# A change to a kernel

A Trainium2 kernel in raw Bass. Each change is traced through the code before it is run; then its result is given, and at the end why.

## The inputs

From the reference program:

~~~python
kernel_name = 'mk_decoder_preln_d2_seqx_r4_e7abf7'
~~~

The reference program's inputs, by name, type and shape:

~~~text
x: float32 [4, 512, 512]
ctx_1024: float32 [4, 512, 256]
L0_attn_in_proj_w: float32 [2048, 512]
L0_attn_conv_w: float32 [1024, 4]
L0_attn_conv_b: float32 [1024]
L0_attn_x_proj_w: float32 [160, 1024]
L0_attn_dt_ln_w: float32 [128]
L0_attn_B_ln_w: float32 [16]
L0_attn_C_ln_w: float32 [16]
L0_attn_dt_proj_w: float32 [1024, 128]
L0_attn_dt_bias: float32 [1024]
L0_attn_A_log: float32 [1024, 16]
L0_attn_D_skip: float32 [1024]
L0_attn_out_proj_w: float32 [512, 1024]
L0_xattn_Wq: float32 [512, 2048]
L0_xattn_Wk: float32 [256, 2048]
L0_xattn_Wv: float32 [256, 2048]
L0_xattn_Wo: float32 [2048, 512]
L0_xattn_gq: float32 [128]
L0_xattn_gk: float32 [128]
L0_ffn_gate_w: float32 [8, 512]
L0_ffn_W: float32 [512, 512]
L0_ffn_atoms: float32 [64, 4096]
L0_ffn_expert_atom_weights: float32 [8, 64]
L0_ffn_importance: float32 [8, 4096]
L0_ffn_mask_idx: int32 [4096]
L1_attn_Wq: float32 [512, 512]
L1_attn_Wk: float32 [512, 512]
L1_attn_Wv: float32 [512, 512]
L1_attn_Wo: float32 [512, 512]
L1_xattn_Wq: float32 [512, 512]
L1_xattn_bq: float32 [512]
L1_xattn_Wk: float32 [256, 512]
L1_xattn_bk: float32 [512]
L1_xattn_Wv: float32 [256, 512]
L1_xattn_bv: float32 [512]
L1_xattn_Wkv_dca: float32 [256, 1024]
L1_xattn_bkv_dca: float32 [1024]
L1_xattn_qn_w: float32 [32]
L1_xattn_qn_b: float32 [32]
L1_xattn_kn_w: float32 [32]
L1_xattn_kn_b: float32 [32]
L1_xattn_kn_dca_w: float32 [32]
L1_xattn_kn_dca_b: float32 [32]
L1_xattn_Wo: float32 [512, 512]
L1_xattn_bo: float32 [512]
L1_ffn_gate_w: float32 [12, 512]
L1_ffn_w1: float32 [12, 64, 512]
L1_ffn_w2: float32 [12, 512, 64]
L1_ffn_w3: float32 [12, 64, 512]
~~~

## The kernel

This version passes the check below. Parts that the changes do not touch are left out, as marked.

~~~python
import math
from contextlib import ExitStack, contextmanager
import numpy as np
import concourse.bass as bass
from concourse import mybir
F32 = mybir.dt.float32
BF16 = mybir.dt.bfloat16
I32 = mybir.dt.int32
U32 = mybir.dt.uint32
ALU = mybir.AluOpType
ACT = mybir.ActivationFunctionType
AX_X = mybir.AxisListType.X
ABSMAX = bass.bass_isa.ReduceOp.absmax
ds = bass.ds
P = 128
NB = 4
S = 512
H = 512
T = NB * S
# ... lines 20 to 24 left out
def section(nc, *names):
    with ExitStack() as ctx:
        sems = [ctx.enter_context(nc.semaphore(n, num=FIRST_SEM + k)) for k, n in enumerate(names)]
# ... lines 28 to 33 left out
    def after(self, ins):
        ins.then_inc(self.sem, 1)
        self.n += 1
        self.eng.wait_ge(self.sem, self.n)
# ... lines 38 to 43 left out
def rsqrt(dve, own, r, v, t, steps=3):
# ... lines 45 to 48 left out
        own.after(dve.scalar_tensor_tensor(out=t, in0=t, scalar=-0.5, in1=v, op0=ALU.mult, op1=ALU.mult))
        own.after(dve.scalar_tensor_tensor(out=r, in0=t, scalar=1.5, in1=r, op0=ALU.add, op1=ALU.mult))
def constants(nc, ident, identb):
    with section(nc, "const_pool", "const_dve") as (block, s_pool, s_dve):
        @block.gpsimd
        def _(pool):
            pool.memset(ident[:], 0.0).then_inc(s_pool, 1)
            pool.wait_ge(s_pool, 1)
            pool.affine_select(out=ident[:], in_=ident[:], compare_op=ALU.not_equal, fill=1.0, base=0,
                               pattern=[[-1, P]], channel_multiplier=1).then_inc(s_pool, 1)
# ... lines 59 to 62 left out
def norm_all(nc, tag, xa, xT, ident, quant=None, loads=(), rows=None, gate=None, keep=None):
    NT, R = NB * TT, 4
    RX = NT if rows is not None or keep is not None else R
    GR = 1 if quant is not None else 2
    by_act = [t for t in range(NT) if (t % 2 if GR == 1 else t < NT // 2)]
    with ExitStack() as ctx:
# ... lines 69 to 77 left out
        with section(nc, f"nm_lg_{tag}", f"nm_le_{tag}", f"nm_xn_{tag}", f"nm_tr_{tag}", f"nm_own_{tag}", f"nm_rs_{tag}", f"nm_ap_{tag}",
# ... lines 79 to 81 left out
            def _(sp):
# ... lines 83 to 86 left out
                if rows is not None:
                    for t in range(NT):
                        sp.wait_ge(s_xn, t + 1)
                        sp.dma_start(rows[t * P:(t + 1) * P, :], xn[:, t, :]).then_inc(s_row, 16)
                    sp.wait_ge(s_row, 16 * NT)
# ... lines 92 to 96 left out
            def _(dve):
# ... lines 98 to 101 left out
                def rounded(t):
# ... lines 103 to 105 left out
                    dve.tensor_scalar(v, v, MAGIC, MAGIC, ALU.add, ALU.subtract).then_inc(s_xn, 1)
# ... lines 107 to 183 left out
        self.xa, self.xT, self.xn, self.banks, self.ident, self.groups = xa, xT, xn, banks, ident, groups
# ... lines 185 to 188 left out
        self.ring = xn.shape[1]
# ... lines 190 to 219 left out
DIN, RK, NS, KW = 1024, 128, 16, 4
# ... lines 221 to 224 left out
PAD = 4
# ... lines 226 to 229 left out
ST = NSP // P
CELLS = H * H
def mamba(nc, A, x_dram, xa, u, gate, owq, dtq, zero, rmw, soft, sgd, bcd, kv, gqk, ident, identb):
    with ExitStack() as ctx:
        def sb(name, shape, dt, c=ctx):
            return c.enter_context(nc.sbuf_tensor(name, shape, dt))
# ... lines 236 to 265 left out
def entry(nc, A, x_dram, xa, xq, u, gate, owq, dtq, wq, cw, cb, dtb, dsk, a_neg, lnw, mx, mxa, winv, wsc, kk, rmw, zero, ident, identb):
    table, locu, tot = rmw[:3]
    rows = CELLS // 4
    zeros = spread(zero[:], rows // P * NE0 // S)
    NT, R = NB * TT, 4
# ... lines 271 to 278 left out
    with ExitStack() as ctx:
        def sb(name, shape, dt=F32):
            return ctx.enter_context(nc.sbuf_tensor(name, shape, dt))
# ... lines 282 to 307 left out
        with section(nc, *(f"en_w{c}" for c in range(HC)), *(f"en_x{b}" for b in range(NB)), "en_aw", "en_idx", "en_idxb",
# ... lines 309 to 340 left out
            def _(pool):
                pool.memset(zero[:], 0.0).then_inc(s_zero, 1)
                pool.iota(spare[:], pattern=[[0, 1]], base=CELLS, channel_multiplier=1,
                          allow_small_or_imprecise_dtypes=True).then_inc(s_sp, 1)
# ... lines 345 to 348 left out
                pool.affine_select(out=low, in_=eq[:], compare_op=ALU.is_gt, fill=0.0, base=0,
                                   pattern=[[0, ST], [-1, P]], channel_multiplier=1).then_inc(s_low, 1)
# ... lines 351 to 418 left out
            def _(dve):
                own = Order(dve, s_own)
                def quantized(i, n, r, w, out):
# ... lines 422 to 427 left out
                    dve.tensor_scalar(out, n, MAGIC, MAGIC, ALU.add, ALU.subtract).then_inc(s_done, 1)
# ... lines 429 to 469 left out
                dve.tensor_tensor(eq[:], along(idxf[:], P), idxb.rearrange("p (i q) -> p i q", q=P),
                                  ALU.is_equal).then_inc(s_eq, 1)
# ... lines 472 to 526 left out
def add_cells(pool, rmw, s_sum, lo, hi):
    table, locu, tot, old, new, s_gather, s_scatter = rmw
    for k in range(lo, hi):
        if k:
            pool.wait_ge(s_scatter, 16 * k)
        pool.indirect_dma_start(old[:, k % 2, :], None, table,
                                bass.IndirectOffsetOnAxis(ap=locu[:, k:k + 1], axis=0)).then_inc(s_gather, 16)
        pool.wait_ge(s_gather, 16 * (k + 1))
        pool.tensor_tensor(new[:, k % 2, :], old[:, k % 2, :], tot[:, k, :], ALU.add).then_inc(s_sum, 1)
        pool.wait_ge(s_sum, k - lo + 1)
        pool.indirect_dma_start(table, bass.IndirectOffsetOnAxis(ap=locu[:, k:k + 1], axis=0),
                                new[:, k % 2, :], None).then_inc(s_scatter, 16)
def in_proj_conv(nc, A, xa, xq, wq, hs, u, gate, owq, dtq, dwq, xwq, sgd, rmw, cw, cb, mx, mxa, winv, wsc, kk,
# ... lines 540 to 547 left out
    with ExitStack() as ctx:
# ... lines 549 to 559 left out
        with section(nc, "ip_mm", "ip_round", "ip_done", "cv_diag_s", "ip_own", "ip_scaled", "ip_silu", "ip_sg0", "ip_sg1",
# ... lines 561 to 575 left out
            def _(pe):
                for k, (what, i) in enumerate(steps):
# ... lines 578 to 584 left out
                    for b in range(NB):
# ... lines 586 to 590 left out
                        else:
                            first = i * P + (DIN if what == "gate" else 0)
# ... lines 593 to 632 left out
            def _(dve):
# ... lines 634 to 646 left out
                def quantized(i):
# ... lines 648 to 650 left out
                    dve.tensor_scalar(out, n, MAGIC, MAGIC, ALU.add, ALU.subtract).then_inc(s_q, 1)
# ... lines 652 to 667 left out
                for k, (what, i) in enumerate(steps):
# ... lines 669 to 675 left out
                    if what == "hs":
                        to, v = hs[:, i, :, PAD:PAD + S], v.rearrange("p (b s) -> p b s", b=NB)
                    else:
                        to = (gate if what == "gate" else u)[:, i, :]
                    own.after(dve.tensor_scalar(to, v, MAGIC, 127.0, ALU.subtract, ALU.min))
                    dve.tensor_scalar(to, to, -128.0, None, ALU.max).then_inc(s_d, 1)
# ... lines 682 to 685 left out
def x_proj(nc, u, xwq, bct, dtq, lnw, kk, bcd, rmw, identb):
    with ExitStack() as ctx:
        def sb(name, shape, dt):
            return ctx.enter_context(nc.sbuf_tensor(name, shape, dt))
# ... lines 690 to 698 left out
        parts = ((0, RK), (RK, NS), (RK + NS, NS))
        with section(nc, "xp_mm", "xp_cp", "xp_q", "xp_tr", "xp_te", "xp_be", "xp_own", "xp_st", "xp_sum") as (
# ... lines 701 to 705 left out
            def _(sp):
                for b in range(NB):
                    sp.wait_ge(s_be, b + 1)
                    sp.dma_start(bcd[:, b * S:(b + 1) * S], bct[:, b * S:(b + 1) * S]).then_inc(s_st, 16)
                sp.wait_ge(s_st, 16 * NB)
# ... lines 711 to 746 left out
            def _(dve):
                own = Order(dve, s_own)
                for b in range(NB):
# ... lines 750 to 770 left out
                    dve.tensor_scalar(q[:, b % 2], x, MAGIC, None, ALU.subtract).then_inc(s_q, 1)
# ... lines 772 to 781 left out
def softplus(nc, xa, u, dtq, dwq, dtb, kk, soft, bcd, rmw):
    with ExitStack() as ctx:
        def sb(name, shape, dt=F32):
            return ctx.enter_context(nc.sbuf_tensor(name, shape, dt))
# ... lines 786 to 791 left out
        with section(nc, "sf_mm", "sf_rnd", "sf_t", "sf_v", "sf_av", "sf_e", "sf_c", "sf_ln", "sf_dt", "sf_du", "sf_own",
# ... lines 793 to 801 left out
            def _(sp):
                for m in range(2 * NS):
                    sp.dma_start(bc[:, m, :], bcd[m, 0:S].partition_broadcast(P)).then_inc(s_bc, 16)
                for b in range(NB):
                    for i in range(PAIRS):
                        n, k = b * PAIRS + i, b * CT + 2 * i
                        sp.wait_ge(s_dt, n + 1)
                        sp.dma_start(dtd[k:k + 2].rearrange("k p s -> p k s"), two(v, b, i)).then_inc(s_st[b % 2], 16)
                        sp.wait_ge(s_du, n + 1)
                        sp.dma_start(dud[k:k + 2].rearrange("k p s -> p k s"), two(e, b, i)).then_inc(s_st[b % 2], 16)
# ... lines 812 to 827 left out
            def _(act):
                def rounded(b):
                    for i in range(PAIRS):
                        n = b * PAIRS + i
                        act.wait_ge(s_mm, n + 1)
                        if b >= 2 and i == 0:
                            act.wait_ge(s_st[b % 2], 32 * PAIRS * (b // 2))
# ... lines 835 to 857 left out
            def _(dve):
                own = Order(dve, s_own)
                def clamped(b):
                    for i in range(PAIRS):
# ... lines 862 to 864 left out
                        dve.tensor_scalar(x, x, MAGIC, S_DT, ALU.subtract, ALU.mult).then_inc(s_t, 1)
                clamped(0)
                for b in range(NB):
                    for i in range(PAIRS):
# ... lines 869 to 871 left out
                        dve.tensor_tensor(c, two(e, b, i), c, ALU.subtract).then_inc(s_c, 1)
# ... lines 873 to 883 left out
GS = 3
POOL_C = (1, 3, 5)
TILES = NB * CT
DT, SG = 3, 2
def scan(nc, A, xa, u, gate, dsk, a_neg, soft, sgd, bcd, kv, ssk, ident):
# ... lines 889 to 892 left out
    with ExitStack() as ctx:
        def sb(name, shape, dt=F32):
            return ctx.enter_context(nc.sbuf_tensor(name, shape, dt))
# ... lines 896 to 910 left out
        dA = ctx.enter_context(nc.psum_tensor("sc_dA", [P, 2, NG, S], F32))
# ... lines 912 to 922 left out
        with section(nc, "st_dA", "st_dBu", "st_h", "st_g", "st_y", "st_u", "st_yg", "st_yr", "st_yq", "st_gp",
# ... lines 924 to 935 left out
            def _(sp):
# ... lines 937 to 946 left out
                def rows(b, m):
# ... lines 948 to 952 left out
                    for first in (m * NG, NS + m * NG):
                        sp.dma_start(bc[:, first:first + NG, :],
                                     bcd[first:first + NG, b * S:(b + 1) * S].partition_broadcast(P)).then_inc(s_bc[m], 16)
# ... lines 956 to 1139 left out
            def _(dve):
# ... lines 1141 to 1146 left out
                for c in range(N):
# ... lines 1148 to 1153 left out
                    to = g[:, c % GS] if m in POOL_C else dA[:, c % 2]
# ... lines 1155 to 1173 left out
def out_proj(nc, A, x_dram, xa, yq, owq, kk, ssk, rkd, xT, gqk, ident):
    R, GROUPS = 4, (0, 8, 14, 16)
    with ExitStack() as ctx:
        def sb(name, shape, dt):
            return ctx.enter_context(nc.sbuf_tensor(name, shape, dt))
# ... lines 1179 to 1184 left out
        with section(nc, "op_mm", "op_out", "op_own", "op_rk_s", "op_rk_st", "op_g2", *(f"op_x{b}" for b in range(NB)),
                     "nm_rs_c0", "nm_xn_c0", "nm_tr_c0", "nm_cp_c0") as (
                block, s_mm, s_out, s_own, s_rk, s_rkst, s_g2, *sems):
# ... lines 1188 to 1200 left out
            def _(pe):
                for t in range(NB * TT):
                    if t >= 4:
                        pe.wait_ge(s_out, t - 3)
# ... lines 1205 to 1220 left out
            def _(dve):
# ... lines 1222 to 1230 left out
                for t in range(NB * TT):
# ... lines 1232 to 1234 left out
                    dve.scalar_tensor_tensor(out=xa[:, t, :], in0=ps[:, t % 4, :], scalar=kk[:, W_OUT:W_OUT + 1],
                                             in1=xa[:, t, :], op0=ALU.mult, op1=ALU.add).then_inc(s_out, 1)
                    dve.wait_ge(s_out, t + 1)
# ... lines 1238 to 1242 left out
        def sb(name, shape, dt=F32):
            return ctx.enter_context(nc.sbuf_tensor(name, shape, dt))
# ... lines 1245 to 1434 left out
XR, YR, GR = 4, 3, 8
# ... lines 1436 to 1444 left out
def experts0(nc, A, d, spare, rows, parts, xa, ident, held, raw_kv):
    NTT = NB * TT
    NA = 2 * NTT
    TL = 2 * T // P + NE0 - 1
    with ExitStack() as ctx:
        def sb(name, shape, dt=F32):
            return ctx.enter_context(nc.sbuf_tensor(name, shape, dt))
        s_x = [held.enter_context(nc.semaphore(f"e0_x{q}")) for q in range(XR)]
        s_g = [held.enter_context(nc.semaphore(f"e0_g{q}")) for q in range(GR)]
        gw = sb("e0_gw", [P, HC, NE0])
        lps = ctx.enter_context(nc.psum_tensor("e0_lps", [P, S], F32))
# ... lines 1456 to 1470 left out
        yt = sb("e0_yt", [P, YR, H])
        gy = sb("e0_gy", [P, GR, H])
# ... lines 1473 to 1499 left out
        number = sb("e0_number", [P, TL])
        ids = sb("e0_ids", [P, TL], U32)
        cum = ctx.enter_context(nc.psum_tensor("e0_cum", [P, 2, NA * NE0], F32))
        whole = ctx.enter_context(nc.psum_tensor("e0_lst", [P, S], F32))
# ... lines 1504 to 1511 left out
        with section(nc, "nm_rs_a1", "nm_xn_a1", "nm_tr_a1", "nm_cp_a1", "k1_mm", "k1_ev", "k1_c0", "k1_c1", "k1_st0", "k1_st1", "k1_st2", "e0_it", "e0_M", "e0_cum", "e0_df", "e0_e2", "e0_rw", "e0_tei", "e0_low", "e0_lst",
# ... lines 1513 to 1520 left out
            def _(sp):
# ... lines 1522 to 1524 left out
                def following(b):
                    sp.wait_ge(s_kmm, 2 * TT * (b - 1))
                    for to, src in context(b):
                        sp.dma_start(to, src).then_inc(s_c[b % 2], 16)
# ... lines 1529 to 1531 left out
                for i in range(TL):
                    sp.wait_ge(s_ye, i + 1)
                    sp.dma_start(parts[i * P:(i + 1) * P, :], yt[:, i % YR, :]).then_inc(s_st[i % YR], 16)
# ... lines 1535 to 1538 left out
                for q in range(YR):
                    sp.wait_ge(s_st[q], 16 * len(range(q, TL, YR)))
# ... lines 1541 to 1543 left out
            def _(pool):
                own = Order(pool, s_ownp)
                pool.iota(it[:], pattern=[[0, NTT], [1, NE0]], base=0, channel_multiplier=0,
                          allow_small_or_imprecise_dtypes=True)
                pool.iota(slot_f[:], pattern=[[1, P]], base=0, channel_multiplier=0,
                          allow_small_or_imprecise_dtypes=True)
                pool.iota(tile_f[:], pattern=[[1, TL]], base=0, channel_multiplier=0,
                          allow_small_or_imprecise_dtypes=True)
                pool.iota(token[:], pattern=[[0, 2], [P, NTT]], base=0, channel_multiplier=0,
                          allow_small_or_imprecise_dtypes=True)
# ... lines 1554 to 1558 left out
                pool.affine_select(out=tri[:], in_=tri[:], compare_op=ALU.is_ge, fill=-1.0, base=0, pattern=[[1, P]],
                                   channel_multiplier=-1).then_inc(s_it, 1)
# ... lines 1561 to 1567 left out
                pool.wait_ge(s_row, 1)
                for q in range(YR):
                    pool.wait_ge(s_st[q], 16 * len(range(q, TL, YR)))
                for n in range(NA):
                    j, k = divmod(n, 2)
                    if n >= GR:
                        pool.wait_ge(s_out, n - GR + 1)
# ... lines 1575 to 1668 left out
            def _(dve):
# ... lines 1670 to 1675 left out
                for j in range(NTT):
# ... lines 1677 to 1680 left out
                for k in range(2):
                    ins = dve.tensor_tensor(M[:, k * NTT:(k + 1) * NTT, :], it[:], along(tf[:, :, k], NE0), ALU.is_equal)
                ins.then_inc(s_M, 1)
                dve.tensor_tensor(rw[:, 0, :], top[:, :, 1], top[:, :, 0], ALU.subtract).then_inc(s_df, 1)
# ... lines 1685 to 1688 left out
                own.after(dve.tensor_scalar(exi[:], pre[:, :, NA - 1], float(P - 1), None, ALU.add))
# ... lines 1690 to 1692 left out
                own.after(dve.tensor_tensor(ex[:, 2, :], ex[:, 1, :], ex[:, 0, :], ALU.subtract))
                own.after(dve.tensor_scalar(ex[:, 3, :], ex[:, 2, :], float(P), -1.0, ALU.mult, ALU.add))
# ... lines 1695 to 1703 left out
                own.after(dve.tensor_tensor(high[:, :, 1, :], spread(tile_f[:], NA), along(dst[:, 2, :], TL), ALU.is_equal))
# ... lines 1705 to 1707 left out
                for q in range(4):
                    lo, hi = q * NA // 4, (q + 1) * NA // 4
                    dve.tensor_tensor(low[:, lo:hi, :], spread(slot_f[:], hi - lo), along(dst[:, 1, lo:hi], P),
                                      ALU.is_equal).then_inc(s_low, 1)
                own.after(dve.tensor_tensor(te[:], along(tile_f[:], NE0), spread(ex[:, 1, :], TL), ALU.is_ge))
                own.after(dve.tensor_reduce(tef[:], te[:], AX_X, ALU.add))
                own.after(dve.tensor_scalar(tef[:], tef[:], float(NE0 - 1), None, ALU.min))
                dve.tensor_copy(tei[:], tef[:]).then_inc(s_tei, 1)
                dve.wait_ge(s_lst, 1)
                own.after(dve.tensor_reduce(number[:], lst.rearrange("p k i -> p i k"), AX_X, ALU.add))
                dve.tensor_copy(ids[:], number[:]).then_inc(s_ids, 1)
                dve.tensor_copy(row_u[:], dst[:, 0, :]).then_inc(s_row, 1)
# ... lines 1720 to 1729 left out
                for i in range(TL):
# ... lines 1731 to 1733 left out
                    if i >= YR:
                        dve.wait_ge(s_st[i % YR], 16 * (i // YR))
                    dve.tensor_copy(yt[:, i % YR, :], yps[:, i % 2, :]).then_inc(s_ye, 1)
                for n in range(NA):
                    j, k = divmod(n, 2)
                    dve.wait_ge(s_g[n % GR], 16 * (n // GR + 1))
                    if k:
                        dve.wait_ge(s_out, n)
                    dve.scalar_tensor_tensor(out=xa[:, j, :], in0=gy[:, n % GR, :], scalar=rw[:, 2 + k, j:j + 1],
                                             in1=xa[:, j, :], op0=ALU.mult, op1=ALU.add).then_inc(s_out, 1)
                    if k:
                        dve.wait_ge(s_out, n + 1)
# ... lines 1746 to 1749 left out
def attn1(nc, A, xa, d, spare, ident, raw_kv, kn, vn, kst, wqc):
    with ExitStack() as ctx:
        def sb(name, shape, dt=F32):
            return ctx.enter_context(nc.sbuf_tensor(name, shape, dt))
# ... lines 1754 to 1773 left out
        with section(nc, "a1_w", "k1_b", "k1_kd", "k1_vd", "k1_ss", "k1_own", *(f"k1_kl{q}" for q in range(3)), *(f"k1_vl{q}" for q in range(3)),
# ... lines 1775 to 1778 left out
            s_mG, s_G, s_tr, s_low, s_mU, s_U, s_mS, s_bias, s_exp, s_wr, s_mZ, s_Z, s_mV, s_V, s_mY, s_ye, s_own = sems[12:]
            @block.sync
            def _(sp):
# ... lines 1782 to 1794 left out
                for i, (to, src) in enumerate(loads):
                    sp.dma_start(to, src).then_inc(s_w if i < HC else s_b, 16)
# ... lines 1797 to 1811 left out
            def _(pool):
                own = Order(pool, s_kown)
                pool.wait_ge(s_b, 16 * (len(loads) - HC))
                parts = ksq[:].rearrange("p (h d) -> p h d", d=HD)
                def summed(x, to):
                    n = HD // 2
                    while n:
                        out = parts[:, :, 0:n] if n > 1 else to
                        own.after(pool.tensor_tensor(out, x[:, :, 0:n], x[:, :, n:2 * n], ALU.add))
                        x, n = parts, n // 2
                for t in range(KV + HC + 1):
# ... lines 1823 to 1832 left out
                    if t >= KV:
                        pool.tensor_tensor(heads, heads, along(mean[:], HD), ALU.subtract).then_inc(s_kd, 1)
                        pool.wait_ge(s_kd, t + 1)
                        continue
                    own.after(pool.tensor_tensor(heads, heads, along(mean[:], HD), ALU.subtract))
                    pool.tensor_tensor(ksq[:], kb[:, q, :], kb[:, q, :], ALU.mult).then_inc(s_kd, 1)
                    pool.wait_ge(s_kd, t + 1)
                    summed(parts, kst[:, 0, t * NH1:(t + 1) * NH1].unsqueeze(2))
# ... lines 1841 to 1909 left out
            def _(dve):
                own = Order(dve, s_own)
# ... lines 1912 to 1958 left out
        def sb(name, shape, dt=F32, c=ctx):
            return c.enter_context(nc.sbuf_tensor(name, shape, dt))
# ... lines 1961 to 1979 left out
def qkv1(nc, A, wq, bq, bo, wo, aff, xT, kr, kn, vn, kst, kT, v, xa, ident, ctx):
# ... lines 1981 to 1985 left out
    with section(nc, "q1_mm", "q1_ev", "q1_sq", "q1_nrm", "q1_kn", "q1_T", "q1_te", "q1_own", "q1_v", "q1_kl0",
                 "q1_kl1") as (block, s_mm, s_ev, s_sq, s_nrm, s_kn, s_T, s_te, s_own, s_v, s_kl0, s_kl1):
# ... lines 1988 to 2053 left out
        def _(dve):
            own = Order(dve, s_own)
# ... lines 2056 to 2080 left out
def heads1(nc, qT, kT, v, wo, xa, ident, ctx):
# ... lines 2082 to 2108 left out
    with section(nc, "h1_S", "h1_bias", "h1_exp", "h1_rl", "h1_pd", "h1_T", "h1_ea", "h1_O", "h1_Oe", "h1_Y", "h1_ye",
                 "h1_own") as (block, s_S, s_bias, s_exp, s_rl, s_pd, s_T, s_ea, s_O, s_Oe, s_Y, s_ye, s_own):
        @block.tensor
        def _(pe):
            def scores(s):
# ... lines 2114 to 2116 left out
                for i, h in enumerate(heads):
                    rows = slice(h * HD, (h + 1) * HD)
                    ins = pe.matmul(ps[:, 2 * (s % 2) + i, :], qT[rows, g, b * S + j * P:b * S + (j + 1) * P],
                                    kT[rows, b, g, :], start=True, stop=True)
# ... lines 2121 to 2200 left out
        def _(dve):
            own = Order(dve, s_own)
# ... lines 2203 to 2206 left out
            for s in range(N + 2):
                if s < N:
# ... lines 2209 to 2212 left out
                    dve.tensor_tensor(dc[:, q], score(s, MAIN, S), along(sm[:, q, 0, 1, :], DCA), ALU.subtract)
# ... lines 2214 to 2227 left out
                    added(*finished(s - 2), YB)
            for j in range(TT):
                added(NB - 1, j, YB - j % 2 * 4)
NE1, FE, SLOTS = 12, 64, 2
CAP = math.ceil(T / NE1 * 1.25)
# ... lines 2233 to 2240 stand in the diff
    with ExitStack() as ctx:
        def sb(name, shape, dt=F32):
            return ctx.enter_context(nc.sbuf_tensor(name, shape, dt))
        s_x = [held.enter_context(nc.semaphore(f"e1_x{q}")) for q in range(XR1)]
        tokens = out.rearrange("b s c -> (b s) c")
        tiles = out.rearrange("b (j p) c -> p (b j) c", p=P)
        gw = sb("e1_gw", [P, HC, NE1])
        w13 = sb("e1_w13", [P, HC, NE1, 2 * FE])
        w2 = sb("e1_w2", [FE, NE1, H])
        lps = ctx.enter_context(nc.psum_tensor("e1_lps", [P, S], F32))
        with ExitStack() as c2:
            xT = c2.enter_context(nc.sbuf_tensor("e1_xT", [P, HC, T], F32))
            norm_all(nc, "e1", xa, xT, ident, loads=[(w13[:], A["e1_w13"]), (w2[:], A["e1_w2"])],
                     rows=rows, gate=(gw, A["e1_gwT"].rearrange("(c p) e -> p c e", p=P), lps))
        xs = sb("e1_xs", [P, XR1, H])
        xsT = sb("e1_xsT", [P, 2, 2, 2, ROOM])
        bs = sb("e1_bs", [FE, 2, ROOM])
        ab = sb("e1_ab", [FE, 2, ROOM])
        hT = sb("e1_hT", [FE, 2, ROOM])
        yt = sb("e1_yt", [P, YR1, H])
        lg = sb("e1_lg", [P, NTT, NE1])
        ex = sb("e1_ex", [P, NTT, NE1])
        sm = sb("e1_sm", [P, 4, NTT])
        w = sb("e1_w", [P, SLOTS, NTT])
        top = sb("e1_top", [P, NTT, 8])
        ti = sb("e1_ti", [P, NTT, 8], U32)
        tf = sb("e1_tf", [P, NTT, 8])
        it = sb("e1_it", [P, NTT, NE1])
        M = sb("e1_M", [P, NA, NE1])
        tot = sb("e1_tot", [P, NE1, NA])
        pre = sb("e1_pre", [P, NE1, NA])
        keep = sb("e1_keep", [P, NE1, NA])
        pos = sb("e1_pos", [P, NA, NE1])
# ... lines 2274 to 2276 left out
        slot_f = sb("e1_slot_f", [P, HALF])
        token = sb("e1_token", [P, SLOTS, NTT])
        lane = sb("e1_lane", [P, 1])
        dst = sb("e1_dst", [P, 7, SLOTS, NTT])
        pieces = sb("e1_pieces", [P, 3, NA], BF16)
# ... lines 2282 to 2287 stand in the diff
        high = sb("e1_high", [P, NA, 2, TL], BF16)
        pairs = sb("e1_pairs", [P, NA, TL], BF16)
        number = sb("e1_number", [P, TL])
        ids = sb("e1_ids", [P, TL], U32)
        ps = ctx.enter_context(nc.psum_tensor("e1_ps", [P, 7, S], F32))
        cum = ps[:, 5:7, 0:NA * NE1]
        lst = ps[:, 4, 0:2 * TL]
        wls = ps[:, 6, 0:3 * TL]
        def turned_ps(e):
            return ps[:, 2 * (e % 2):2 * (e % 2) + 2, 0:2 * ROOM].rearrange("p a (c t) -> p a c t", c=2)
# ... lines 2298 to 2311 stand in the diff
                pool.iota(it[:], pattern=[[0, NTT], [1, NE1]], base=0, channel_multiplier=0,
                          allow_small_or_imprecise_dtypes=True)
                pool.iota(slot_f[:], pattern=[[1, HALF]], base=0, channel_multiplier=0,
                          allow_small_or_imprecise_dtypes=True)
                pool.iota(tile_f[:], pattern=[[1, TL]], base=0, channel_multiplier=0,
                          allow_small_or_imprecise_dtypes=True)
# ... lines 2318 to 2323 stand in the diff
                pool.memset(keep[:, :, 0:1], 0.0)
                pool.affine_select(out=tri[:], in_=tri[:], compare_op=ALU.is_ge, fill=-1.0, base=0, pattern=[[1, P]],
                                   channel_multiplier=-1).then_inc(s_it, 1)
                pool.wait_ge(s_ids, 1)
                def taken(t):
                    if t >= XR1:
                        pool.wait_ge(s_xT, t - XR1 + 1)
                    pool.indirect_dma_start(xs[:, t % XR1, :], None, rows,
                                            bass.IndirectOffsetOnAxis(ap=ids[:, t:t + 1], axis=0)
                                            ).then_inc(s_x[t % XR1], 16)
# ... lines 2334 to 2341 stand in the diff
                for e in range(NE1):
                    for t in range(2 * e + XR1, 2 * e + XR1 + 2):
                        if t < TL:
                            taken(t)
                    if e:
# ... lines 2347 to 2352 stand in the diff
                pe.wait_ge(s_it, 1)
                pe.wait_ge(s_M, 1)
                pe.matmul(cum[:, 0, :], ones[:], M[:].rearrange("p a e -> p (a e)"), start=True, stop=True)
                pe.matmul(cum[:, 1, :], tri[:], M[:].rearrange("p a e -> p (a e)"), start=True, stop=True).then_inc(s_cum, 1)
                for a in range(NA):
# ... lines 2358 to 2361 left out
                def turned(e):
                    if e >= 2:
                        pe.wait_ge(s_xe, e - 1)
                    for h in range(2):
                        t = 2 * e + h
                        pe.wait_ge(s_x[t % XR1], 16 * (t // XR1 + 1))
                        for c in range(HC):
                            ins = pe.transpose(turned_ps(e)[:, c // 2, c % 2, h * HALF:(h + 1) * HALF],
                                               xs[:, t % XR1, c * P:(c + 1) * P], ident[:])
# ... lines 2371 to 2379 left out
                def outputs(e):
                    pe.wait_ge(s_hT, e + 1)
                    for h in range(2):
                        if e:
                            pe.wait_ge(s_ya if h else s_yd, e)
                        pe.matmul(ps[:, 5 + h, :], hT[:, e % 2, h * HALF:(h + 1) * HALF], w2[:, e, :], start=True,
# ... lines 2386 to 2394 left out
                for e in range(NE1 + 1):
                    if e + 1 < NE1:
                        turned(e + 1)
                    if e < NE1:
# ... lines 2399 to 2402 left out
            def _(act):
                act.wait_ge(s_cen, 1)
                act.activation(ex[:], lg[:], ACT.Exp).then_inc(s_ex, 1)
                for e in range(NE1 + 1):
                    if e < NE1:
# ... lines 2408 to 2412 left out
                        if e >= 2:
                            act.wait_ge(s_y, 2 * (e - 1))
                        act.activation(hT[:, e % 2, :], ab[:, e % 2, :], ACT.Silu).then_inc(s_hT, 1)
                    if e:
                        t = 2 * (e - 1) + 1
# ... lines 2418 to 2423 stand in the diff
            @block.vector
            def _(dve):
                own = Order(dve, s_own)
                own.after(dve.tensor_copy(lg[:].rearrange("p j e -> p (j e)"), lps[:, 0:NTT * NE1]))
                own.after(dve.tensor_reduce(sm[:, 0, :], lg[:], AX_X, ALU.max))
                dve.tensor_tensor(lg[:], lg[:], along(sm[:, 0, :], NE1), ALU.subtract).then_inc(s_cen, 1)
# ... lines 2430 to 2432 left out
                own.after(dve.tensor_tensor(ex[:], ex[:], along(sm[:, 2, :], NE1), ALU.mult))
                for j in range(NTT):
                    ins = dve.max(top[:, j, :], ex[:, j, :])
                own.after(ins)
                for j in range(NTT):
# ... lines 2438 to 2441 left out
                for k in range(SLOTS):
                    ins = dve.tensor_tensor(M[:, k * NTT:(k + 1) * NTT, :], it[:], along(tf[:, :, k], NE1), ALU.is_equal)
# ... lines 2444 to 2446 left out
                own.after(dve.tensor_tensor(w[:], top[:, :, 0:SLOTS].rearrange("p j k -> p k j"),
                                            spread(sm[:, 3, :], SLOTS), ALU.mult))
                dve.wait_ge(s_cum, 1)
                own.after(dve.tensor_copy(tot[:], cum[:, 0, :].rearrange("p (a e) -> p e a", e=NE1)))
                own.after(dve.tensor_tensor_scan(pre[:].rearrange("p e a -> p (e a)"), keep[:].rearrange("p e a -> p (e a)"),
                                                 tot[:].rearrange("p e a -> p (e a)"), 0.0, ALU.mult, ALU.add))
                own.after(dve.tensor_tensor(pos[:], cum[:, 1, :].rearrange("p (a e) -> p a e", e=NE1),
                                            pre[:].rearrange("p e a -> p a e"), ALU.add))
                own.after(dve.tensor_tensor(pos[:], pos[:], M[:], ALU.mult))
                rank, over, half, first, hi, lo, expert = (dst[:, i] for i in range(7))
                own.after(dve.tensor_reduce(rank.rearrange("p k j -> p (k j)"), pos[:], AX_X, ALU.add))
                dve.tensor_copy(expert, tf[:, :, 0:SLOTS].rearrange("p j k -> p k j"))
                dve.tensor_scalar(over, rank, float(CAP), None, ALU.is_gt)
                dve.tensor_scalar(first, rank, -1.0, None, ALU.add)
                own.after(dve.tensor_scalar(half, rank, float(HALF), None, ALU.is_gt))
                dve.scalar_tensor_tensor(out=hi, in0=expert, scalar=2.0, in1=half, op0=ALU.mult, op1=ALU.add)
                own.after(dve.scalar_tensor_tensor(out=lo, in0=half, scalar=-float(HALF), in1=first, op0=ALU.mult,
                                                   op1=ALU.add))
                own.after(dve.scalar_tensor_tensor(out=lo, in0=over, scalar=2.0 * T, in1=lo, op0=ALU.mult, op1=ALU.add))
                hi, lo, group = (x.rearrange("p k j -> p (k j)") for x in (hi, lo, token[:]))
                own.after(dve.tensor_tensor(pairs[:], spread(tile_f[:], NA), along(hi, TL), ALU.is_equal))
                dve.tensor_tensor(high[:, :, 0, :], pairs[:], along(group, TL), ALU.mult)
                own.after(dve.tensor_scalar(high[:, :, 1, :], pairs[:], lane[:], None, ALU.mult))
                for q in range(4):
# ... lines 2471 to 2482 stand in the diff
                own.after(dve.tensor_copy(pieces[:, 1], rest[:, 0]))
                own.after(dve.tensor_tensor(rest[:, 1], rest[:, 0], pieces[:, 1], ALU.subtract))
                own.after(dve.tensor_copy(pieces[:, 2], rest[:, 1]))
                for i in range(3):
                    ins = dve.tensor_tensor(part[:, :, i, :], pairs[:], along(pieces[:, i], TL), ALU.mult)
# ... lines 2488 to 2497 left out
                for e in range(NE1 + 1):
                    if e + 1 < NE1:
                        turned(e + 1)
                    if e < NE1:
                        dve.wait_ge(s_bs, e + 1)
                        if e >= 2:
                            dve.wait_ge(s_hT, e - 1)
                        dve.tensor_tensor(ab[:, e % 2, :], hidden_ps(e)[0:FE, :], bs[:, e % 2, :], ALU.mult).then_inc(s_ab, 1)
                    if e:
                        t = 2 * (e - 1)
# ... lines 2508 to 2514 stand in the diff
    rows = nc.dram_tensor("token_rows", (T, H), F32, kind="Internal").ap()
    soft = tuple(nc.dram_tensor(n, (NB * CT, P, S), F32, kind="Internal").ap() for n in ("scan_dt", "scan_dtu"))
    keys = nc.dram_tensor("cross_keys", (XH * NB, P, S), F32, kind="Internal").ap()
    values = nc.dram_tensor("cross_values", (XH * NB, P, TT, XD), F32, kind="Internal").ap()
    rkd = nc.dram_tensor("cross_rk", (XH * NB, S), F32, kind="Internal").ap()
    sgd = nc.dram_tensor("scan_gate", (CT, P, T), F32, kind="Internal").ap()
    bcd = nc.dram_tensor("scan_bc", (2 * NS, T), BF16, kind="Internal").ap()
# ... lines 2522 to 2525 left out
    parts = nc.dram_tensor("expert_rows", ((2 * T // P + NE0 - 1) * P, H), F32, kind="Internal").ap()
    with ExitStack() as ctx:
        ident = ctx.enter_context(nc.sbuf_tensor("ident", [P, P], F32))
        identb = ctx.enter_context(nc.sbuf_tensor("identb", [P, P], BF16))
        constants(nc, ident, identb)
        locu = ctx.enter_context(nc.sbuf_tensor("locu", [P, ST], U32))
# ... lines 2532 to 2538 left out
        xa = ctx.enter_context(nc.sbuf_tensor("xa", [P, NB * TT, H], F32))
        with ExitStack() as c1:
            u = c1.enter_context(nc.sbuf_tensor("u", [P, CT, T], BF16))
            gqk = c1.enter_context(nc.sbuf_tensor("c0_gqk", [P, 1], F32))
            spare = first_columns(u)
            with ExitStack() as c2:
                gate = c2.enter_context(nc.sbuf_tensor("gate", [P, CT, T], BF16))
                owq = c2.enter_context(nc.sbuf_tensor("owq", [P, CT, H], BF16))
                dtq = c2.enter_context(nc.sbuf_tensor("dtq", [P, T], BF16))
                zero = c2.enter_context(nc.sbuf_tensor("zero", [P, S], F32))
                mamba(nc, A, x_dram, xa, u, gate, owq, dtq, zero, rmw, soft, sgd, bcd, (keys, values, rkd), gqk, ident,
                      identb)
            d = c1.enter_context(nc.sbuf_tensor("e0_d", [P, HC, NE0, H], F32))
            cross0(nc, A, xa, spare, gqk, ident, table, d, keys, values, rkd)
            experts0(nc, A, d, spare, rows, parts, xa, ident, ctx, raw_kv)
# ... lines 2554 to 2560 stand in the diff
    d = {"x": i["x"]}
    for n in ("in_proj_w", "x_proj_w", "dt_proj_w", "out_proj_w"):
        d[n + "T"] = c(i["L0_attn_" + n].T)
    for n in ("conv_b", "dt_bias", "D_skip"):
        d[n] = c(i["L0_attn_" + n].reshape(CT, P).T)
# ... lines 2566 to 2568 left out
    d["gqk"] = np.stack([i["L0_xattn_gq"], i["L0_xattn_gk"]], axis=1)
    d["ctxT"] = c(i["ctx_1024"].reshape(T, CC).T)
    d["c0_wq"] = c(i["L0_xattn_Wq"].reshape(HC, P, XH, XD).transpose(2, 1, 0, 3))
    kv = np.stack([i["L0_xattn_Wk"].reshape(KC, P, XH, XD), i["L0_xattn_Wv"].reshape(KC, P, XH, XD)], axis=3)
# ... lines 2573 to 2576 left out
    d["importanceT"] = c(i["L0_ffn_importance"].T)
    d["mask_idx"] = i["L0_ffn_mask_idx"]
    d["mask_idxT"] = c(i["L0_ffn_mask_idx"].reshape(ST, P).T)
    d["e0_gwT"] = c(i["L0_ffn_gate_w"].T)
    d["e0_wT"] = c(i["L0_ffn_W"].T)
    for n in ("q", "k", "o"):
        d["a1_w" + n] = i["L1_attn_W" + n]
    d["a1_wvT"] = c(i["L1_attn_Wv"].T)
# ... lines 2585 to 2587 left out
    k, v = apart(np.concatenate([i["L1_xattn_Wk"], i["L1_xattn_Wv"]], axis=-1))
    kd, vd = i["L1_xattn_Wkv_dca"][:, :H], i["L1_xattn_Wkv_dca"][:, H:]
    d["c1_wkv"] = c(np.stack([k, v, kd, vd]).reshape(4, KC, P, H).transpose(2, 0, 1, 3))
    last = d["ctxT"].reshape(KC, P, NB, S)[:, :, :, S - P:].transpose(2, 1, 0, 3)
# ... lines 2592 to 2598 left out
    d["c1_aff"] = c(np.stack([np.tile(i["L1_xattn_" + n], HG) for n in ("qn_w", "qn_b", "kn_w", "kn_b", "kn_dca_w",
                                                                        "kn_dca_b")], axis=1))
    d["e1_gwT"] = c(i["L1_ffn_gate_w"].T)
    w13 = np.concatenate([i["L1_ffn_w1"], i["L1_ffn_w3"]], axis=1)
    d["e1_w13"] = c(w13.reshape(NE1, 2 * FE, HC, P).transpose(3, 2, 0, 1))
    d["e1_w2"] = c(i["L1_ffn_w2"].transpose(2, 0, 1))
    return d
def kernel(**inputs):
# ... lines 2607 to 2609 left out
    arrays, A = {}, {}
    for name, a in _laid_out(inputs).items():
        arrays[f"in_{name}_dram"] = a
        A[name] = nc.dram_tensor(f"in_{name}_dram", a.shape, mybir.dt.from_np(a.dtype), kind="ExternalInput").ap()
    out = nc.dram_tensor("out_0_dram", (NB, S, H), F32, kind="ExternalOutput").ap()
# ... lines 2615 to 2617 left out
~~~

## The check

Each version is built for the chip and then run in the instruction-level simulator with its race detector on. The run must end, and the outputs must be finite and agree with the reference within bounds. A version can fail by a data race, a semaphore race, a deadlock, NaN or inf, wrong values, a read of memory that it has not written, or a refusal by the build. The simulator fills memory that was never written with NaN and refuses most reads of bytes that still belong to an earlier tile.

## Change 1, to the kernel above

~~~diff
--- before.py
+++ after.py
@@ -2233,8 +2233,9 @@
 HALF = P
 ROOM = 2 * HALF
 NTT = NB * TT
-XR1, YR1 = 6, 4
-def experts1(nc, A, rows, xa, out, ident, held):
+XR1, YR1 = 6, 8
+LAST_TWO = NTT - 2
+def experts1(nc, A, rows, parts, xa, out, ident, held):
     NA = SLOTS * NTT
     TL = 2 * NE1
     assert CAP <= ROOM
@@ -2282,6 +2283,11 @@
         rest = sb("e1_rest", [P, 2, NA])
         part = sb("e1_part", [P, NA, 3, TL], BF16)
         wl = sb("e1_wl", [P, TL])
+        spill = sb("e1_spill", [P, TL])
+        own_row = sb("e1_own_row", [P, SLOTS, 2])
+        own_u = sb("e1_own_u", [P, SLOTS, 2], U32)
+        own_w = sb("e1_own_w", [P, SLOTS, 2])
+        gy = sb("e1_gy", [P, SLOTS, 2, H])
         unused = sb("e1_unused", [P, TL])
         to = sb("e1_to", [P, TL], U32)
         low = sb("e1_low", [P, NA, HALF], BF16)
@@ -2298,14 +2304,22 @@
         def hidden_ps(e):
             return lps[:, 0:ROOM] if e % 2 else ps[:, 4, 0:ROOM]
         with section(nc, "e1_it", "e1_cen", "e1_exs", "e1_M", "e1_cum", "e1_low", "e1_lst", "e1_ids", "e1_part", "e1_wls", "e1_wl", "e1_xT", "e1_xe",
-                     "e1_h", "e1_bs", "e1_ab", "e1_hT", "e1_y", "e1_ya", "e1_yd", "e1_sum", "e1_out", "e1_own", "e1_ownp") as (
+                     "e1_h", "e1_bs", "e1_ab", "e1_hT", "e1_y", "e1_ya", "e1_yd", "e1_sum", "e1_out", "e1_row", "e1_get",
+                     "e1_cmb", "e1_own", "e1_ownp", *(f"e1_st{q}" for q in range(YR1))) as (
                 block, s_it, s_cen, s_ex, s_M, s_cum, s_low, s_lst, s_ids, s_part, s_wls, s_wl, s_xT, s_xe, s_h, s_bs, s_ab, s_hT, s_y, s_ya,
-                s_yd, s_sum, s_out, s_own, s_ownp):
+                s_yd, s_sum, s_out, s_row, s_get, s_cmb, s_own, s_ownp, *s_st):
             @block.sync
             def _(sp):
                 for j in range(NTT):
                     sp.dma_start(tiles[:, j, :], xa[:, j, :]).then_inc(s_out, 16)
-                sp.wait_ge(s_out, 16 * NTT)
+                for t in range(TL):
+                    sp.wait_ge(s_ya if t % 2 else s_yd, t // 2 + 1)
+                    sp.dma_start(parts[t * HALF:(t + 1) * HALF, :], yt[:, t % YR1, :]).then_inc(s_st[t % YR1], 16)
+                sp.wait_ge(s_sum, 32 * NE1)
+                for i in range(2):
+                    sp.wait_ge(s_cmb, SLOTS * (i + 1))
+                    sp.dma_start(tiles[:, LAST_TWO + i, :], xa[:, LAST_TWO + i, :]).then_inc(s_out, 16)
+                sp.wait_ge(s_out, 16 * (NTT + 2))
             @block.gpsimd
             def _(pool):
                 own = Order(pool, s_ownp)
@@ -2318,6 +2332,8 @@
                 pool.iota(token[:], pattern=[[0, SLOTS], [P, NTT]], base=0, channel_multiplier=0,
                           allow_small_or_imprecise_dtypes=True)
                 pool.iota(lane[:], pattern=[[0, 1]], base=1, channel_multiplier=1, allow_small_or_imprecise_dtypes=True)
+                pool.iota(spill[:], pattern=[[0, NE1], [P, 2]], base=T - 2 * P, channel_multiplier=1,
+                          allow_small_or_imprecise_dtypes=True)
                 pool.memset(ones[:], 1.0)
                 pool.memset(tri[:], 0.0)
                 own.after(pool.memset(keep[:], 1.0))
@@ -2334,8 +2350,7 @@
                 def given(t):
                     pool.wait_ge(s_ya if t % 2 else s_yd, t // 2 + 1)
                     pool.indirect_dma_start(tokens, bass.IndirectOffsetOnAxis(ap=to[:, t:t + 1], axis=0),
-                                            yt[:, t % YR1, :], None, bounds_check=T - 1, oob_is_err=False,
-                                            compute_op=ALU.add).then_inc(s_sum, 16)
+                                            yt[:, t % YR1, :], None, compute_op=ALU.add).then_inc(s_sum, 16)
                 for t in range(XR1):
                     taken(t)
                 pool.wait_ge(s_out, 16 * NTT)
@@ -2347,6 +2362,14 @@
                         pool.wait_ge(s_sum, 32 * e)
                     for t in (2 * e, 2 * e + 1):
                         given(t)
+                pool.wait_ge(s_row, 1)
+                for q in range(YR1):
+                    pool.wait_ge(s_st[q], 16 * len(range(q, TL, YR1)))
+                for i in range(2):
+                    for k in range(SLOTS):
+                        pool.indirect_dma_start(gy[:, k, i, :], None, parts,
+                                                bass.IndirectOffsetOnAxis(ap=own_u[:, k, i:i + 1], axis=0)
+                                                ).then_inc(s_get, 16)
                 pool.wait_ge(s_sum, 32 * NE1)
             @block.tensor
             def _(pe):
@@ -2418,6 +2441,7 @@
                         act.wait_ge(s_y, t + 1)
                         if t >= YR1:
                             act.wait_ge(s_sum, 32 * ((t - YR1) // 2 + 1))
+                            act.wait_ge(s_st[t % YR1], 16 * (t // YR1))
                         if e == 1:
                             act.wait_ge(s_wl, 1)
                         act.activation(yt[:, t % YR1, :], ps[:, 6, :], ACT.Copy, scale=wl[:, t:t + 1]).then_inc(s_ya, 1)
@@ -2471,12 +2495,21 @@
                     a, z = q * NA // 4, (q + 1) * NA // 4
                     dve.tensor_tensor(low[:, a:z, :], spread(slot_f[:], z - a), along(lo[:, a:z], HALF),
                                       ALU.is_equal).then_inc(s_low, 1)
+                dve.scalar_tensor_tensor(out=own_row[:], in0=expert[:, :, LAST_TWO:], scalar=float(ROOM),
+                                         in1=first[:, :, LAST_TWO:], op0=ALU.mult, op1=ALU.add)
+                own.after(dve.tensor_scalar(own_w[:], over[:, :, LAST_TWO:], -1.0, 1.0, ALU.mult, ALU.add))
+                own.after(dve.tensor_tensor(own_row[:], own_row[:], own_w[:], ALU.mult))
+                dve.tensor_copy(own_u[:], own_row[:]).then_inc(s_row, 1)
                 dve.wait_ge(s_lst, 1)
                 own.after(dve.tensor_reduce(number[:], lst.rearrange("p (k i) -> p i k", k=2), AX_X, ALU.add))
-                dve.tensor_scalar(unused[:], number[:], 0.0, float(T), ALU.is_equal, ALU.mult)
                 own.after(dve.tensor_scalar(number[:], number[:], 1.0, None, ALU.subtract))
                 dve.tensor_scalar(ids[:], number[:], 0.0, None, ALU.max).then_inc(s_ids, 1)
-                dve.scalar_tensor_tensor(out=to[:], in0=unused[:], scalar=1.0 + 1.0 / T, in1=number[:], op0=ALU.mult, op1=ALU.add)
+                own.after(dve.tensor_scalar(unused[:], number[:], 0.0, float(T), ALU.is_lt, ALU.mult))
+                own.after(dve.tensor_tensor(number[:], number[:], unused[:], ALU.add))
+                dve.tensor_scalar(unused[:], number[:], float(T - 2 * P), None, ALU.is_ge)
+                own.after(dve.tensor_tensor(spill[:], spill[:], number[:], ALU.subtract))
+                own.after(dve.tensor_tensor(spill[:], spill[:], unused[:], ALU.mult))
+                dve.tensor_tensor(to[:], spill[:], number[:], ALU.add)
                 whole = w[:].rearrange("p k j -> p (k j)")
                 own.after(dve.tensor_copy(pieces[:, 0], whole))
                 own.after(dve.tensor_tensor(rest[:, 0], whole, pieces[:, 0], ALU.subtract))
@@ -2508,7 +2541,17 @@
                         dve.wait_ge(s_y, t + 1)
                         if t >= YR1:
                             dve.wait_ge(s_sum, 32 * ((t - YR1) // 2 + 1))
+                            dve.wait_ge(s_st[t % YR1], 16 * (t // YR1))
                         dve.tensor_scalar(yt[:, t % YR1, :], ps[:, 5, :], wl[:, t:t + 1], None, ALU.mult).then_inc(s_yd, 1)
+                dve.wait_ge(s_out, 16 * NTT)
+                dve.wait_ge(s_get, 16 * SLOTS * 2)
+                for i in range(2):
+                    for k in range(SLOTS):
+                        if k:
+                            dve.wait_ge(s_cmb, i * SLOTS + k)
+                        x = xa[:, LAST_TWO + i, :]
+                        dve.scalar_tensor_tensor(out=x, in0=gy[:, k, i, :], scalar=own_w[:, k, i:i + 1], in1=x,
+                                                 op0=ALU.mult, op1=ALU.add).then_inc(s_cmb, 1)
 def program(nc, A, out):
     x_dram = A["x"].rearrange("b (j p) c -> p (b j) c", p=P)
     table = nc.dram_tensor("sparse_table", (CELLS + P, NE0), F32, kind="Internal").ap()
@@ -2554,7 +2597,7 @@
             kst = c1.enter_context(nc.sbuf_tensor("k1_st", [P, 3, NB * TT * NH1], F32))
             attn1(nc, A, xa, d, spare, ident, raw_kv, kn, vn, kst, wqc)
             cross1(nc, A, xa, d, spare, ident, kn, vn, kst, wqc)
-        experts1(nc, A, rows, xa, out, ident, ctx)
+        experts1(nc, A, rows, parts, xa, out, ident, ctx)
 def _laid_out(inputs):
     i = {k: np.asarray(v) for k, v in inputs.items()}
     c = np.ascontiguousarray
~~~

### Trace

1. Hunks, in order.
   - YR1 goes 4 to 8, LAST_TWO = 14, and `parts` becomes an argument.
   - New SBUF: `spill` [P,24], `own_row`, `own_u`, `own_w` [P,2,2], `gy` [P,2,2,512]. `yt` doubles.
   - New semaphores: s_row, s_get, s_cmb, s_st[0..7].
   - SP stores every `yt` slot to `parts`, then restores tiles 14 and 15.
   - Pool: a `spill` iota, `given` without bounds_check, and four gathers into `gy`.
   - ACT and DVE: an extra s_st wait before a `yt` slot is reused.
   - DVE: own_row arithmetic, new `to` arithmetic, and a final combine into xa[14] and xa[15].
   - The caller passes `parts`.

2. Constants: T = 2048, NTT = 16, NE1 = 12, TL = 24, HALF = 128, ROOM = 256, CAP = ceil(213.3) = 214. The unpacking order ends `s_sum, s_out, s_row, s_get, s_cmb, s_own, s_ownp, *s_st`, and the names end "e1_sum", "e1_out", "e1_row", "e1_get", "e1_cmb", "e1_own", "e1_ownp", e1_st0..7. They match. The section now has 35 names, against the 256 semaphores on the core, of which some are reserved. FIRST_SEM is left out.

3. Space. `yt` grows by 8192 bytes and `gy` adds 8192, so growth is about 16.7 KB. The printed tensors of experts1 come to about 134 KB: w13 24576, w2 24576, xs 12288, xsT 8192, yt 16384, gy 8192, low 8192, part 4608 and smaller ones. With xa (32768) that is near 167 KB, against about 212,800 usable bytes. The `locu`/rmw tensors that stay allocated are partly unseen, but about 45 KB remain for them. During norm_all the new tensors do not exist yet. No overflow shows.

4. Does `to` stay in range without the bounds check? `number` is token+1, or 0 where unused. After the subtract it is token or -1. `unused = (number < 0) * 2048` makes an unused entry -1 + 2048 = 2047. The second `unused` is number >= 1792. Then spill' = (spill - number) * unused and to = spill' + number, which is token below 1792 and the spill row otherwise. The iota gives 1792 + 128*(t%2) + p, pattern 12*2 = 24 columns, max 1792+128+127 = 2047. All indices are legal.

5. Are indices unique within one scatter, and across two in flight? For t = 0 the spill rows are 1792..1919, one per partition. For t = 1 they are 1920..2047. Real tokens below 1792 occur once per expert, since a token's two slots name different experts. `pool.wait_ge(s_sum, 32 * e)` separates expert pairs. The DMA page of the Trainium skill says that overlapping accumulates lose additions; none overlap here.

6. Ordering of the new `to` chain. `ids` reads `number` and is not waited on itself, but the following `own.after(... unused ...)` waits on a later instruction of the in-order DVE before `number` is overwritten. The next `unused` write is followed by own.after on `spill`, so both are complete before the multiply. The product is awaited before `to`. `pool` reads `to` only after s_yd >= 1, incremented by a DVE instruction much later. `spill` is written before `own.after(pool.memset(keep...))`, and so before the s_it increment. DVE's own s_it wait is in left-out lines, but M is computed from `it[:]`, and pe waits s_M; `tile_f` rests on the same event. Each Q7 core works in order on its own partitions, so s_it covers `spill`.

7. Does own_row name the stored row? A slot goes to tile 2*expert+half, lane first-128*half. Its row in `parts` is (2*expert+half)*128 + first - 128*half = 256*expert + first. That is exactly `expert * ROOM + first`. Rank 128 gives half 0, first 127; rank 129 gives half 1, lane 0. `hi` and `lo` are rebound, but `first`, `over` and `expert` still name dst[3], dst[1], dst[6], and no printed line overwrites them. For rank > 214, own_w = 0 and row 0 is read with weight 0. The maximum row is 11*256+213 = 3029. `parts` has at least 32*128 rows, and 3072 are written.

8. Is the router weight applied twice or never? `yt` carries `wl[:, t]` already, and own_w is only 0 or 1. The combine adds own_w * gy, so each slot counts once. Row 0 and unused lanes hold finite values, since unused lanes gather token 0 (`ids` max 0).

9. `yt` reuse. t = 0..7 wait for nothing new. For t = 8, DVE waits s_sum >= 32 and s_st[0] >= 16. For t = 15, ACT waits s_sum >= 32*4 and s_st[7] >= 16. For t = 23, s_sum >= 32*8 and s_st[7] >= 32. s_sum at 32 is reachable only by the first pair, because pool waits before the second. On s_st[q] the next store is issued after the slot is rewritten, which follows the wait, so two stores never share it in flight.

10. Could SP hang the pipe? SP waits in t order for s_yd >= 1, s_ya >= 1, s_yd >= 2 and so on. None depends on a later t. Its first s_sum wait comes after all 24 stores, and pool reaches 384 without s_cmb. Pool then waits 48 on each s_st (3 stores each) and gathers. DVE waits s_get >= 64. SP waits s_cmb. No cycle.

11. Gathers: four DMAs share s_get, which the DMA page warns about for partial counts. The only wait is for the full 64, so no partial count is trusted. `own_u` is complete by s_row >= 1. The index operand is [P,1] U32, as in `taken`. `parts` was last touched in an earlier section, whose gathers DVE consumed.

12. Final combine. DVE waits `s_out, 16 * NTT` = 256, so the initial reads of xa[14] and xa[15] are over. Could the later stores fill that count? They are issued after s_cmb >= 2, which DVE reaches after this wait. Pool's wait for 256 precedes s_sum 384, which SP also needs. k = 1 waits s_cmb >= 1 for i = 0 and >= 3 for i = 1. (1,0) follows (0,1) unwaited, but DVE is strict FIFO and touches another tile, so s_cmb = 2 means tile 14 is done.

13. The last store against the spill adds: SP holds `s_sum, 32 * NE1` = 384, so every accumulate has landed, and the first stores landed before pool's first scatter. Rows 1792..2047 are overwritten whole. All counts of s_out (288), s_st, s_cmb, s_row and s_get are met by waits before the section ends.

14. Operands: a [P,1] fp32 `own_w` scalar with two fp32 SBUF tensors is legal on DVE. The casts to U32 hold integers below 4096, exact in fp32. All new operands sit in SBUF or DRAM, and no PSUM bank changes use.

15. Weighing: no fault was found. The riskiest access is the overwrite of tiles 14 and 15 in `out`, where garbage accumulates land. `sp.wait_ge(s_sum, 32 * NE1)` closes it, with `s_cmb` for the source. The remaining doubt is unseen SBUF allocations and semaphore numbering. The forecast is that the version passes.

Verdict before the run: it passes the check (chance of passing: 88 in 100).

### Result

The version passed the check. It also gave the right result on a Trainium2 chip.

## Why change 1 passed

A near version failed with a data race:

~~~text
RaceCondition: Single-core race (core 0)
READ(out_0_dram) without proper synchronization with prior op WRITE(out_0_dram) that updates e1_sum to 16, but this READ only waited on e1_sum >= 0 since its last clear or decrement (1130 increments before that are not counted). Both are SDMA packets (numbered per (queue, engine) ring, over the whole run, in the order their producers registered them): prior is packet #143 on SWDGE queue 0 (qPoolDynamic) engine 12; current is packet #144 on SWDGE queue 0 (qPoolDynamic) engine 8: different SDMA engines of one queue, and nothing but a waited semaphore orders packets across engines. Remedy: wait t [cut]
[cut]
~~~

From that version to this one (the hunks that bear on the fault; 3 others are left out):

~~~diff
--- before.py
+++ after.py
@@ -2283,9 +2284,9 @@
         part = sb("e1_part", [P, NA, 3, TL], BF16)
         wl = sb("e1_wl", [P, TL])
-        spill = sb("e1_spill", [P, 1])
-        own_row = sb("e1_own_row", [P, SLOTS])
-        own_u = sb("e1_own_u", [P, SLOTS], U32)
-        own_w = sb("e1_own_w", [P, SLOTS])
-        gy = sb("e1_gy", [P, SLOTS, H])
+        spill = sb("e1_spill", [P, TL])
+        own_row = sb("e1_own_row", [P, SLOTS, 2])
+        own_u = sb("e1_own_u", [P, SLOTS, 2], U32)
+        own_w = sb("e1_own_w", [P, SLOTS, 2])
+        gy = sb("e1_gy", [P, SLOTS, 2, H])
         unused = sb("e1_unused", [P, TL])
         to = sb("e1_to", [P, TL], U32)
@@ -2316,7 +2317,8 @@
                     sp.dma_start(parts[t * HALF:(t + 1) * HALF, :], yt[:, t % YR1, :]).then_inc(s_st[t % YR1], 16)
                 sp.wait_ge(s_sum, 32 * NE1)
-                sp.wait_ge(s_cmb, SLOTS)
-                sp.dma_start(tiles[:, NTT - 1, :], xa[:, NTT - 1, :]).then_inc(s_out, 16)
-                sp.wait_ge(s_out, 16 * (NTT + 1))
+                for i in range(2):
+                    sp.wait_ge(s_cmb, SLOTS * (i + 1))
+                    sp.dma_start(tiles[:, LAST_TWO + i, :], xa[:, LAST_TWO + i, :]).then_inc(s_out, 16)
+                sp.wait_ge(s_out, 16 * (NTT + 2))
             @block.gpsimd
             def _(pool):
@@ -2331,5 +2333,5 @@
                           allow_small_or_imprecise_dtypes=True)
                 pool.iota(lane[:], pattern=[[0, 1]], base=1, channel_multiplier=1, allow_small_or_imprecise_dtypes=True)
-                pool.iota(spill[:], pattern=[[0, 1]], base=T - P + 1, channel_multiplier=1,
+                pool.iota(spill[:], pattern=[[0, NE1], [P, 2]], base=T - 2 * P, channel_multiplier=1,
                           allow_small_or_imprecise_dtypes=True)
                 pool.memset(ones[:], 1.0)
@@ -2492,15 +2496,19 @@
                     dve.tensor_tensor(low[:, a:z, :], spread(slot_f[:], z - a), along(lo[:, a:z], HALF),
                                       ALU.is_equal).then_inc(s_low, 1)
-                dve.scalar_tensor_tensor(out=own_row[:], in0=expert[:, :, NTT - 1], scalar=float(ROOM),
-                                         in1=first[:, :, NTT - 1], op0=ALU.mult, op1=ALU.add)
-                own.after(dve.tensor_scalar(own_w[:], over[:, :, NTT - 1], -1.0, 1.0, ALU.mult, ALU.add))
+                dve.scalar_tensor_tensor(out=own_row[:], in0=expert[:, :, LAST_TWO:], scalar=float(ROOM),
+                                         in1=first[:, :, LAST_TWO:], op0=ALU.mult, op1=ALU.add)
+                own.after(dve.tensor_scalar(own_w[:], over[:, :, LAST_TWO:], -1.0, 1.0, ALU.mult, ALU.add))
                 own.after(dve.tensor_tensor(own_row[:], own_row[:], own_w[:], ALU.mult))
                 dve.tensor_copy(own_u[:], own_row[:]).then_inc(s_row, 1)
                 dve.wait_ge(s_lst, 1)
                 own.after(dve.tensor_reduce(number[:], lst.rearrange("p (k i) -> p i k", k=2), AX_X, ALU.add))
-                dve.tensor_scalar(unused[:], number[:], 0.0, spill[:], ALU.is_equal, ALU.mult)
                 own.after(dve.tensor_scalar(number[:], number[:], 1.0, None, ALU.subtract))
                 dve.tensor_scalar(ids[:], number[:], 0.0, None, ALU.max).then_inc(s_ids, 1)
-                dve.tensor_tensor(to[:], unused[:], number[:], ALU.add)
+                own.after(dve.tensor_scalar(unused[:], number[:], 0.0, float(T), ALU.is_lt, ALU.mult))
+                own.after(dve.tensor_tensor(number[:], number[:], unused[:], ALU.add))
+                dve.tensor_scalar(unused[:], number[:], float(T - 2 * P), None, ALU.is_ge)
+                own.after(dve.tensor_tensor(spill[:], spill[:], number[:], ALU.subtract))
+                own.after(dve.tensor_tensor(spill[:], spill[:], unused[:], ALU.mult))
+                dve.tensor_tensor(to[:], spill[:], number[:], ALU.add)
                 whole = w[:].rearrange("p k j -> p (k j)")
                 own.after(dve.tensor_copy(pieces[:, 0], whole))
~~~

The likeliest break is the pair of accumulating scatters that `for t in (2 * e, 2 * e + 1):` issues with no wait between them. `pool.wait_ge(s_sum, 32 * e)` separates only one pair from the next, so safety rests on the two index columns never naming a common row.

In the near version `spill` is `[P, 1]` with base `T - P + 1`. After the subtract, an unused lane p gets row 1920 + p in every column, while real tokens of that tile keep their rows. The second scatter of a pair can therefore touch a row the first is still adding to. The message fits: a READ of `out_0_dram` against a WRITE that brings `e1_sum` to 16, having waited only for `e1_sum >= 0`. That is likely t = 0 against t = 1; the message does not name the columns or rows.

Here `pattern=[[0, NE1], [P, 2]]` with base `T - 2 * P` gives even columns rows 1792 to 1919 and odd columns 1920 to 2047, one per lane. `float(T - 2 * P), None, ALU.is_ge` sends real tokens of those tiles there too. Other tokens occur once per expert. SP rewrites both tiles after `sp.wait_ge(s_sum, 32 * NE1)`. The DMA skill page states the rule: a write landing between an accumulate's read and write is lost, so the earlier semaphore must be waited on.

The trace in hindsight. The forecast was right. Step 5 decided it: it asked whether rows are unique within one scatter and across two in flight, and the two row blocks are what the near version lacks. Step 13 closed the overwrite of both tiles.
Step 3 is slightly off: "growth is about 16.7 KB". Recounted, `yt` adds 8192 bytes, `gy` 8192, `spill` 96 and the three own tensors 48, so 16,528 bytes; nothing hung on it.
The rest recounts correctly: 35 names, row 3029, `s_sum` 384, `s_out` 288, `s_get` 64.
The left-out allocations (step 3), `FIRST_SEM` (step 2) and DVE's `s_it` wait (step 6) were open; the pass settles that the build accepts the space and numbering and that the detector reports no race there.

To carry over. When dummy lanes of an accumulating scatter are redirected to real rows, check that the rows named, real tokens included, are disjoint within each DMA and across all DMAs in flight without a completion wait between them.
